# A change to a kernel

A Trainium2 kernel in Tile for eight cores. Each change is traced through the code before it is run; then its result is given, and at the end why.

## The inputs

From the reference program:

~~~python
kernel_name = 'mk_adj_preln_d2_adj_r2_bd4ff5'
~~~

The reference program's inputs, by name, type and shape, before any split over the cores:

~~~text
x: bfloat16 [16, 512, 128]
adj: bfloat16 [512, 512]
L0_gnn_Wg0: bfloat16 [128, 128]
L0_gnn_bg0: bfloat16 [128]
L0_gnn_Wg1: bfloat16 [128, 128]
L0_gnn_bg1: bfloat16 [128]
L0_gnn_Wih: bfloat16 [4, 512, 128]
L0_gnn_Whh: bfloat16 [4, 512, 128]
L0_gnn_bih: bfloat16 [4, 512]
L0_gnn_bhh: bfloat16 [4, 512]
L1_gnn_W1: bfloat16 [256, 128]
L1_gnn_b1: bfloat16 [256]
L1_gnn_g1: bfloat16 [256]
L1_gnn_be1: bfloat16 [256]
L1_gnn_W2: bfloat16 [128, 256]
L1_gnn_b2: bfloat16 [128]
L1_gnn_g2: bfloat16 [128]
L1_gnn_be2: bfloat16 [128]
~~~

## The kernel

This version passes the check below.

~~~python
import concourse.tile as tile
from concourse import bass, mybir
from concourse.masks import make_identity
BF = mybir.dt.bfloat16
F32 = mybir.dt.float32
ACT = mybir.ActivationFunctionType
ALU = mybir.AluOpType
AX = mybir.AxisListType
NB = 2
T = 512
D = 128
EPS = 1e-5
GROUPS = [list(range(8))]
SLOT_GATE = [1, 0, 2, 3]
def input_shard_spec() -> dict[str, tuple]:
    return {"x": (("core_a", "core_b", "hbm"), None, None)}
def kernel(tc: tile.TileContext, ins: dict, outs: list) -> None:
    nc = tc.nc
    out = outs[0]
    V, S, G, PE = nc.vector, nc.scalar, nc.gpsimd, nc.tensor
    with tc.sbuf_pool(name="cst", bufs=1) as cst, tc.sbuf_pool(name="wk", bufs=2) as wk, tc.psum_pool(
        name="ps", bufs=4
    ) as pp:
        def big():
            return pp.tile([128, 2, 512], F32, name="big")
        xt = cst.tile([128, NB, 4, D], BF, name="xt")
        nc.sync.dma_start(out=xt[:], in_=ins["x"][:].rearrange("b (p c) f -> p b c f", c=4))
        adj = cst.tile([128, 4, T], BF, name="adj")
        nc.scalar.dma_start(out=adj[:], in_=ins["adj"][:].rearrange("(i p) s -> p i s", p=128))
        wg = cst.tile([128, 2, D], BF, name="wg")
        nc.sync.dma_start(out=wg[:, 0, :], in_=ins["L0_gnn_Wg0"][:, :])
        nc.sync.dma_start(out=wg[:, 1, :], in_=ins["L0_gnn_Wg1"][:, :])
        wih = cst.tile([128, 4, 4, D], BF, name="wih")
        nc.scalar.dma_start(out=wih[:], in_=ins["L0_gnn_Wih"][:].rearrange("l (g p) h -> p l g h", p=128))
        whh = cst.tile([128, 3, 4, D], BF, name="whh")
        nc.sync.dma_start(out=whh[:], in_=ins["L0_gnn_Whh"][1:4].rearrange("l (g p) h -> p l g h", p=128))
        w1 = cst.tile([128, 2, D], BF, name="w1")
        nc.sync.dma_start(out=w1[:], in_=ins["L1_gnn_W1"][:].rearrange("(i p) d -> p i d", p=128))
        w2 = cst.tile([128, 256], BF, name="w2")
        nc.sync.dma_start(out=w2[:], in_=ins["L1_gnn_W2"][:, :])
        bgr = cst.tile([1, 2, D], BF, name="bgr")
        nc.sync.dma_start(out=bgr[:, 0, :], in_=ins["L0_gnn_bg0"][:].unsqueeze(0))
        nc.sync.dma_start(out=bgr[:, 1, :], in_=ins["L0_gnn_bg1"][:].unsqueeze(0))
        bl = cst.tile([4, 2, 4, D], BF, name="bl")
        nc.scalar.dma_start(out=bl[:, 0], in_=ins["L0_gnn_bih"][:].rearrange("l (g j) -> g l j", g=4))
        nc.scalar.dma_start(out=bl[:, 1], in_=ins["L0_gnn_bhh"][:].rearrange("l (g j) -> g l j", g=4))
        gb = cst.tile([128, 6], BF, name="gb")
        nc.sync.dma_start(out=gb[:, 0:2], in_=ins["L1_gnn_g1"][:].rearrange("(i p) -> p i", p=128))
        nc.sync.dma_start(out=gb[:, 2:4], in_=ins["L1_gnn_be1"][:].rearrange("(i p) -> p i", p=128))
        nc.sync.dma_start(out=gb[:, 4:5], in_=ins["L1_gnn_g2"][:].unsqueeze(1))
        nc.sync.dma_start(out=gb[:, 5:6], in_=ins["L1_gnn_be2"][:].unsqueeze(1))
        identf = cst.tile([128, 128], F32, name="identf")
        make_identity(nc, identf[:])
        ident = cst.tile([128, 128], BF, name="ident")
        V.tensor_copy(ident[:], identf[:])
        idh = cst.tile([128, 128], BF, name="idh")
        V.tensor_scalar(idh[:], identf[:], 0.5, None, ALU.mult)
        idq = cst.tile([128, 128], BF, name="idq")
        V.tensor_scalar(idq[:], identf[:], 0.25, None, ALU.mult)
        neghalf = cst.tile([128, 8], F32, name="neghalf")
        G.memset(neghalf[:], -0.5)
        ones = cst.tile([128, 512], BF, name="ones")
        G.memset(ones[:], 1.0)
        onehot = cst.tile([4, 4, 256], BF, name="onehot")
        for s in range(4):
            g = SLOT_GATE[s]
            V.tensor_copy(onehot[:, s, :], ident[0:4, g : g + 1].to_broadcast([4, 256]))
        bscale = cst.tile([4, 1], F32, name="bscale")
        V.tensor_scalar(bscale[:], identf[0:4, 2:3], 0.5, 0.5, ALU.mult, ALU.add)
        bias = cst.tile([4, 4, D], BF, name="bias")
        blf = cst.tile([4, 4, D], F32, name="blf")
        V.tensor_tensor(blf[:], bl[:, 0], bl[:, 1], ALU.add)
        V.tensor_scalar(bias[:], blf[:], bscale[:], None, ALU.mult)
        def rstd_of(st, n, extra=None):
            mv = wk.tile([128, n, 2], F32, name="mv")
            for k in range(n):
                V.bn_aggr(mv[:, k, :], st[:, k, :])
            ve = wk.tile([128, n], F32, name="ve")
            V.tensor_scalar(ve[:], mv[:, :, 1], EPS, None, ALU.add)
            r = wk.tile([128, n], F32, name="rstd")
            G.tensor_tensor(r[:], ve[:], neghalf[:, 0:n], ALU.pow)
            return mv, r
        h0 = cst.tile([128, NB, 4, D], BF, name="h0")
        for b in range(NB):
            st = wk.tile([128, 4, 6], F32, name="st")
            for c in range(4):
                V.bn_stats(st[:, c, :], xt[:, b, c, :])
            mv, r = rstd_of(st, 4)
            for c in range(4):
                V.tensor_scalar(h0[:, b, c, :], xt[:, b, c, :], mv[:, c, 0:1], r[:, c : c + 1], ALU.subtract, ALU.mult)
            V.tensor_scalar(h0[:, b], h0[:, b], 0.0, None, ALU.max)
        adjT = cst.tile([128, 4, T], BF, name="adjT")
        for cc in range(2):
            ps = big()
            for c2 in range(2):
                c = 2 * cc + c2
                for i in range(4):
                    PE.matmul(ps[:, c2, 128 * i : 128 * i + 128], lhsT=adj[:, i, c::4], rhs=ident[:], start=True, stop=True)
            S.activation(adjT[:, 2 * cc : 2 * cc + 2, :], ps[:], ACT.Copy)
        ps = big()
        for c in range(4):
            PE.matmul(ps[0:1, 0, :], lhsT=ones[:, 0:1], rhs=adjT[:, c, :], start=c == 0, stop=c == 3)
        rsum = cst.tile([1, T], BF, name="rsum")
        V.tensor_copy(rsum[:], ps[0:1, 0, :])
        wihT = cst.tile([128, 4, 4, D], BF, name="wihT")
        whhT = cst.tile([128, 3, 4, D], BF, name="whhT")
        def wtrans(dst, src, hh):
            ps = big()
            for s in range(4):
                g = SLOT_GATE[s]
                m = (idh if g == 2 else idq) if hh else (ident if g == 2 else idh)
                PE.matmul(ps[:, 0, 128 * s : 128 * s + 128], lhsT=src[:, g, :], rhs=m[:], start=True, stop=True)
            S.activation(dst.rearrange("p s j -> p (s j)"), ps[:, 0, :], ACT.Copy)
        wtrans(wihT[:, 0], wih[:, 0], False)
        hA = [cst.tile([128, T], BF, name=f"hA{b}") for b in range(NB)]
        for b in range(NB):
            ps = big()
            for c in range(4):
                PE.matmul(ps[:, 0, :], lhsT=h0[:, b, c, :], rhs=adjT[:, c, :], start=c == 0, stop=c == 3)
            ag = wk.tile([128, T], BF, name="ag")
            V.tensor_copy(ag[:], ps[:, 0, :])
            ps2 = big()
            PE.matmul(ps2[:, 0, :], lhsT=bgr[:, 0, :], rhs=rsum[:], start=True, stop=False)
            PE.matmul(ps2[:, 0, :], lhsT=wg[:, 0, :], rhs=ag[:], start=False, stop=True)
            h1 = wk.tile([128, T], BF, name="h1")
            S.activation(h1[:], ps2[:, 0, :], ACT.Relu)
            ps3 = big()
            for c in range(4):
                PE.matmul(ps3[:, 0, 128 * c : 128 * c + 128], lhsT=h1[:, c::4], rhs=wg[:, 1, :], start=True, stop=True)
            m1 = wk.tile([128, 4, D], BF, name="m1")
            V.tensor_copy(m1[:].rearrange("p c f -> p (c f)"), ps3[:, 0, :])
            ps4 = big()
            PE.matmul(ps4[:, 0, :], lhsT=bgr[:, 1, :], rhs=rsum[:], start=True, stop=False)
            for c in range(4):
                PE.matmul(ps4[:, 0, :], lhsT=m1[:, c, :], rhs=adjT[:, c, :], start=False, stop=c == 3)
            S.activation(hA[b][:], ps4[:, 0, :], ACT.Relu)
        for l in range(1, 4):
            wtrans(wihT[:, l], wih[:, l], True)
            wtrans(whhT[:, l - 1], whh[:, l - 1], True)
        ps = big()
        w1T = cst.tile([128, 2, D], BF, name="w1T")
        w2T = cst.tile([128, 2, D], BF, name="w2T")
        for i in range(2):
            PE.matmul(ps[:, 0, 128 * i : 128 * i + 128], lhsT=w1[:, i, :], rhs=ident[:], start=True, stop=True)
        for i in range(2):
            PE.matmul(ps[:, 0, 256 + 128 * i : 384 + 128 * i], lhsT=w2[:, 128 * i : 128 * i + 128], rhs=ident[:], start=True, stop=True)
        V.tensor_copy(w1T[:].rearrange("p i f -> p (i f)"), ps[:, 0, 0:256])
        V.tensor_copy(w2T[:].rearrange("p i f -> p (i f)"), ps[:, 0, 256:512])
        def step(l, x_ap, h_ap, C, N, W, out_ap, nm):
            first = h_ap is None
            slots = [1, 2, 3] if first else [0, 1, 2, 3]
            s0 = slots[0]
            ps = big()
            pv = ps[:].rearrange("p a n -> p (a n)")[:, 0 : 4 * W].rearrange("p (s n) -> p s n", s=4)
            perbank = 512 // W
            for a in range(4 // perbank):
                lo, hi = max(a * perbank, s0), (a + 1) * perbank
                PE.matmul(pv[:, lo:hi, 0:N], lhsT=bias[:, l, :], rhs=onehot[:, lo:hi, 0:N], start=True, stop=False, skip_group_check=True)
            for s in slots:
                PE.matmul(pv[:, s, 0:N], lhsT=wihT[:, l, s, :], rhs=x_ap, start=False, stop=first, skip_group_check=True)
            if not first:
                for s in slots:
                    PE.matmul(pv[:, s, 0:N], lhsT=whhT[:, l - 1, s, :], rhs=h_ap, start=False, stop=True, skip_group_check=True)
            t = wk.tile([128, 4, W], BF, name="t" + nm)
            S.activation(t[:, s0:4, 0:N], pv[:, s0:4, 0:N], ACT.Tanh)
            Cn = wk.tile([128, W], BF, name="C" + nm)
            if first:
                V.scalar_tensor_tensor(Cn[:, 0:N], t[:, 1, 0:N], 1.0, t[:, 2, 0:N], ALU.add, ALU.mult)
            else:
                u = wk.tile([128, W], BF, name="u" + nm)
                V.scalar_tensor_tensor(u[:, 0:N], t[:, 1, 0:N], 1.0, t[:, 2, 0:N], ALU.add, ALU.mult)
                v = wk.tile([128, W], BF, name="v" + nm)
                V.scalar_tensor_tensor(v[:, 0:N], t[:, 0, 0:N], 1.0, C[:, 0:N], ALU.add, ALU.mult)
                V.scalar_tensor_tensor(Cn[:, 0:N], v[:, 0:N], 0.5, u[:, 0:N], ALU.mult, ALU.add)
            tcn = wk.tile([128, W], BF, name="k" + nm)
            S.activation(tcn[:, 0:N], Cn[:, 0:N], ACT.Tanh, scale=0.5)
            V.scalar_tensor_tensor(out_ap, t[:, 3, 0:N], 1.0, tcn[:, 0:N], ALU.add, ALU.mult)
            return Cn
        hB = [cst.tile([128, T], BF, name=f"hB{b}") for b in range(NB)]
        hD = [cst.tile([128, 128], BF, name=f"hD{b}") for b in range(NB)]
        for half in range(2):
            for b in range(NB):
                sl = slice(256 * half, 256 * half + 256)
                step(0, hA[b][:, sl], None, None, 256, 256, hB[b][:, sl], f"p1{b}")
        for l, win, N, W in ((1, 2, 256, 256), (2, 3, 170, 256), (3, 4, 128, 128)):
            Cs = [None, None]
            hs = [None, None]
            for j in range(win):
                for b in range(NB):
                    xin = hB[b][:, j : win * (N - 1) + j + 1 : win]
                    last = j == win - 1
                    if not last:
                        hn = wk.tile([128, W], BF, name=f"h{l}{b}")
                        hout = hn[:, 0:N]
                    else:
                        hout = xin if l < 3 else hD[b][:]
                    Cs[b] = step(l, xin, hs[b], Cs[b], N, W, hout, f"{l}{b}")
                    hs[b] = hout
        cs = wk.tile([128, 4], F32, name="rs")
        dg = wk.tile([128, 4], F32, name="dg")
        junk = wk.tile([128, 128], F32, name="junk")
        V.tensor_reduce(cs[:], adj[:], AX.X, ALU.add)
        for i in range(4):
            V.tensor_tensor(junk[:], adj[:, i, 128 * i : 128 * i + 128], identf[:], ALU.mult)
            V.tensor_reduce(dg[:, i : i + 1], junk[:], AX.X, ALU.add)
        ps = big()
        for j in range(4):
            for i in range(4):
                PE.matmul(ps[:, 0, j : j + 1], lhsT=adj[:, i, 128 * j : 128 * j + 128], rhs=ones[:, 0:1], start=i == 0, stop=i == 3)
        deg = wk.tile([128, 4], F32, name="deg")
        V.tensor_tensor(deg[:], ps[:, 0, 0:4], cs[:], ALU.add)
        V.tensor_tensor(deg[:], deg[:], dg[:], ALU.subtract)
        V.tensor_scalar(deg[:], deg[:], 1.0, None, ALU.add)
        dinv = cst.tile([128, 4], F32, name="dinv")
        G.tensor_tensor(dinv[:], deg[:], neghalf[:, 0:4], ALU.pow)
        ps = big()
        dgm = wk.tile([128, 4, 128], F32, name="dgm")
        for i in range(4):
            V.tensor_scalar(dgm[:, i, :], identf[:], dinv[:, i : i + 1], None, ALU.mult)
        onesf = cst.tile([128, 1], F32, name="onesf")
        G.memset(onesf[:], 1.0)
        for i in range(4):
            PE.matmul(ps[0:1, 0, 128 * i : 128 * i + 128], lhsT=onesf[:], rhs=dgm[:, i, :], start=True, stop=True)
        drow = wk.tile([1, 512], F32, name="drow")
        V.tensor_copy(drow[:], ps[0:1, 0, :])
        ps = big()
        for c in range(4):
            PE.matmul(ps[:, 0, c : c + 1], lhsT=drow[0:1, c::4], rhs=onesf[0:1, :], start=True, stop=True)
        dinvc = cst.tile([128, 4], F32, name="dinvc")
        V.tensor_copy(dinvc[:], ps[:, 0, 0:4])
        an = wk.tile([128, 4, T], BF, name="an")
        for i in range(4):
            V.tensor_scalar(an[:, i, :], adj[:, i, :], dinv[:, i : i + 1], None, ALU.mult)
            V.scalar_tensor_tensor(
                an[:, i, 128 * i : 128 * i + 128], identf[:], dinv[:, i : i + 1], an[:, i, 128 * i : 128 * i + 128], ALU.mult, ALU.add
            )
        ahT = cst.tile([128, 4, T], BF, name="ahT")
        for cc in range(2):
            ps = big()
            for c2 in range(2):
                c = 2 * cc + c2
                for i in range(4):
                    PE.matmul(ps[:, c2, 128 * i : 128 * i + 128], lhsT=an[:, i, c::4], rhs=ident[:], start=True, stop=True)
            V.tensor_copy(ahT[:, 2 * cc : 2 * cc + 2, :], ps[:])
        x2 = cst.tile([128, NB, 4, D], F32, name="x2")
        f = cst.tile([128, NB, 4, D], BF, name="f")
        for b in range(NB):
            ps = big()
            for c in range(4):
                src = hB[b][:, c::4] if c < 3 else hD[b][:]
                PE.matmul(ps[:, 0, 128 * c : 128 * c + 128], lhsT=src, rhs=idh[:], start=True, stop=True)
            V.tensor_tensor(x2[:, b].rearrange("p c f -> p (c f)"), ps[:, 0, :], xt[:, b].rearrange("p c f -> p (c f)"), ALU.add)
            st = wk.tile([128, 4, 6], F32, name="st")
            for c in range(4):
                V.bn_stats(st[:, c, :], x2[:, b, c, :])
            mv, r = rstd_of(st, 4)
            r2 = wk.tile([128, 4], F32, name="r2")
            V.tensor_tensor(r2[:], r[:], dinvc[:], ALU.mult)
            for c in range(4):
                V.tensor_scalar(f[:, b, c, :], x2[:, b, c, :], mv[:, c, 0:1], r2[:, c : c + 1], ALU.subtract, ALU.mult)
            V.tensor_scalar(f[:, b], f[:, b], 0.0, None, ALU.max)
        st1 = cst.tile([128, 2, NB, 6], F32, name="st1")
        zps = []
        for b in range(NB):
            ps = big()
            for c in range(4):
                PE.matmul(ps[:, 0, :], lhsT=f[:, b, c, :], rhs=ahT[:, c, :], start=c == 0, stop=c == 3)
            ag = wk.tile([128, T], BF, name="ag")
            S.activation(ag[:], ps[:, 0, :], ACT.Copy)
            z = big()
            for i in range(2):
                PE.matmul(z[:, i, :], lhsT=w1T[:, i, :], rhs=ag[:], start=True, stop=True)
            for i in range(2):
                V.bn_stats(st1[:, i, b, :], z[:, i, :])
            zps.append(z)
        def exchange(mine, n, nm):
            every = cst.tile([128, 8, n], F32, name="every" + nm)
            with tc.collective(replica_groups=GROUPS, shared_outs=[every[:]], sems=1) as cc:
                (recv,) = cc.sems
                inc = cc.remote_dma_broadcast_einops(every[:], mine, remote_sem=recv, repeat="R p f -> S p R f")
                cc.wait_inc(recv, inc, acquire=[every[:]])
            return every
        ev1 = exchange(st1[:].rearrange("p i b k -> p (i b k)"), 24, "1")
        def bn_coef(recs, gcol, bcol, nm):
            n = len(recs)
            mv = wk.tile([128, n, 2], F32, name="bmv" + nm)
            for i, rec in enumerate(recs):
                tmp = wk.tile([128, 16, 6], F32, name="btmp")
                V.tensor_copy(tmp[:].rearrange("p (r b) k -> p r b k", b=2), rec)
                V.bn_aggr(mv[:, i, :], tmp[:].rearrange("p r k -> p (r k)"))
            ve = wk.tile([128, n], F32, name="bve" + nm)
            V.tensor_scalar(ve[:], mv[:, :, 1], EPS, None, ALU.add)
            rr = wk.tile([128, n], F32, name="brr" + nm)
            G.tensor_tensor(rr[:], ve[:], neghalf[:, 0:n], ALU.pow)
            sc = wk.tile([128, n], F32, name="bsc" + nm)
            V.tensor_tensor(sc[:], rr[:], gcol, ALU.mult)
            sh = wk.tile([128, n], F32, name="bsh" + nm)
            V.tensor_tensor(sh[:], mv[:, :, 0], sc[:], ALU.mult)
            V.tensor_tensor(sh[:], bcol, sh[:], ALU.subtract)
            return sc, sh
        e1 = ev1[:].rearrange("p r (i b k) -> p r i b k", i=2, b=NB)
        sc1, sh1 = bn_coef([e1[:, :, i] for i in range(2)], gb[:, 0:2], gb[:, 2:4], "1")
        st2 = cst.tile([128, NB, 6], F32, name="st2")
        ops = []
        for b in range(NB):
            hh = wk.tile([128, 2, T], BF, name="hh")
            for i in range(2):
                S.activation(hh[:, i, :], zps[b][:, i, :], ACT.Relu, bias=sh1[:, i : i + 1], scale=sc1[:, i : i + 1])
            po = big()
            for i in range(2):
                PE.matmul(po[:, 0, :], lhsT=w2T[:, i, :], rhs=hh[:, i, :], start=i == 0, stop=i == 1)
            V.bn_stats(st2[:, b, :], po[:, 0, :])
            ops.append(po)
        ev2 = exchange(st2[:].rearrange("p b k -> p (b k)"), 12, "2")
        e2 = ev2[:].rearrange("p r (b k) -> p r b k", b=NB)
        sc2, sh2 = bn_coef([e2], gb[:, 4:5], gb[:, 5:6], "2")
        y = cst.tile([128, NB, 4, D], BF, name="y")
        for b in range(NB):
            yT = wk.tile([128, T], BF, name="yT")
            S.activation(yT[:], ops[b][:, 0, :], ACT.Identity, bias=sh2[:], scale=sc2[:])
            ps = big()
            for c in range(4):
                PE.matmul(ps[:, 0, 128 * c : 128 * c + 128], lhsT=yT[:, c::4], rhs=ident[:], start=True, stop=True)
            V.tensor_tensor(y[:, b].rearrange("p c f -> p (c f)"), ps[:, 0, :], x2[:, b].rearrange("p c f -> p (c f)"), ALU.add)
        yall = cst.tile([128, 8, NB * 4 * D], BF, name="yall")
        with tc.collective(replica_groups=GROUPS, shared_outs=[yall[:]], sems=1) as cc:
            (recv,) = cc.sems
            inc = cc.remote_dma_broadcast_einops(
                yall[:], y[:].rearrange("p b c f -> p (b c f)"), remote_sem=recv, repeat="R p f -> S p R f"
            )
            cc.wait_inc(recv, inc, acquire=[yall[:]])
        nc.sync.dma_start(
            out=out[:].rearrange("(r b) (p c) f -> p r b (c f)", r=8, c=4),
            in_=yall[:].rearrange("p r (b e) -> p r b e", b=NB),
        )
~~~

## The check

Each version is built for the chip and then run in the instruction-level simulator with its race detector on. The run must end, and the outputs must be finite and agree with the reference within bounds. A version can fail by a data race, a semaphore race, a deadlock, NaN or inf, wrong values, a read of memory that it has not written, or a refusal by the build. The simulator fills memory that was never written with NaN and refuses most reads of bytes that still belong to an earlier tile. Tile gives a tile its slot at its first write; tiles of one tag take their slots in the order in which the code first writes them, while other ready work may be reordered; a deadlock over slots is found when the kernel is built.

## Change 1, to the kernel above

~~~diff
--- before.py
+++ after.py
@@ -1,5 +1,6 @@
 import concourse.tile as tile
 from concourse import bass, mybir
+from concourse.libnrt import PhysicalAddress, get_dma_mask_from_physical, logical_to_physical_core_id
 from concourse.masks import make_identity
 BF = mybir.dt.bfloat16
 F32 = mybir.dt.float32
@@ -323,13 +324,32 @@
                 PE.matmul(ps[:, 0, 128 * c : 128 * c + 128], lhsT=yT[:, c::4], rhs=ident[:], start=True, stop=True)
             V.tensor_tensor(y[:, b].rearrange("p c f -> p (c f)"), ps[:, 0, :], x2[:, b].rearrange("p c f -> p (c f)"), ALU.add)
         yall = cst.tile([128, 8, NB * 4 * D], BF, name="yall")
+        ov = out[:].rearrange("(r b) (p c) f -> p r b (c f)", r=8, c=4)
         with tc.collective(replica_groups=GROUPS, shared_outs=[yall[:]], sems=1) as cc:
             (recv,) = cc.sems
-            inc = cc.remote_dma_broadcast_einops(
-                yall[:], y[:].rearrange("p b c f -> p (b c f)"), remote_sem=recv, repeat="R p f -> S p R f"
-            )
-            cc.wait_inc(recv, inc, acquire=[yall[:]])
-        nc.sync.dma_start(
-            out=out[:].rearrange("(r b) (p c) f -> p r b (c f)", r=8, c=4),
-            in_=yall[:].rearrange("p r (b e) -> p r b e", b=NB),
-        )
+            for arm in tc.SwitchCoreId([mybir.EngineType.Pool, mybir.EngineType.SP]):
+                lg = arm.logical
+                rank = lg % 8
+                node = arm.node_id_4
+                if rank == 0:
+                    n = 0
+                    for r in range(1, 8):
+                        ps_ = logical_to_physical_core_id(lg + r, node, trn_type="TRN2")
+                        n += bin(get_dma_mask_from_physical(ps_, arm.pa.phys)).count("1")
+                    cc.wait_entry_barrier(synchronizes=[yall[:]])
+                    cc.wait_inc(recv, n, acquire=[yall[:]])
+                    nc.sync.dma_start(
+                        out=ov[:, 1:8], in_=yall[:, 1:8].rearrange("p r (b e) -> p r b e", b=NB)
+                    )
+                else:
+                    p0 = logical_to_physical_core_id(lg - rank, node, trn_type="TRN2")
+                    pa = PhysicalAddress.from_phys(p0, node_id=node)
+                    cc.remote_dma(
+                        yall[:, rank, :],
+                        y[:].rearrange("p b c f -> p (b c f)"),
+                        remote_sem=recv,
+                        pid=pa.pnc,
+                        routing_id=pa.rid,
+                        dma_engine_mask=get_dma_mask_from_physical(arm.pa.phys, p0),
+                    )
+        nc.scalar.dma_start(out=ov[:, 0], in_=y[:].rearrange("p b c f -> p b (c f)"))
~~~

### Trace

**Step 1. Hunks.**
- Hunk 1 adds an import of `PhysicalAddress`, `get_dma_mask_from_physical` and `logical_to_physical_core_id`. It touches no memory.
- Hunk 2a adds `ov`, a view of `out` as `p r b (c f)`. It moves no data.
- Hunk 2b removes the broadcast of `y`, its `inc`, the wait on every core, and the full store on `nc.sync`.
- Hunk 2c adds `tc.SwitchCoreId([Pool, SP])`. Rank 0 takes an entry-barrier wait, a wait for `n` on `recv`, and a store of `ov[:, 1:8]`. Every other rank makes one `remote_dma` of `y` into `yall[:, rank, :]`.
- Hunk 2d adds a store of `ov[:, 0]` from `y` on `nc.scalar`, on every core.
- No PSUM bank, pool tag or shape changes. `yall` keeps 8 × 1024 × 2 = 16384 bytes per partition.

**Step 2. Shapes and dtypes.**
`out` is viewed as r=8, b=2, p=128, c=4, f=128, so (16, 512, 128). `(c f)` is contiguous in DRAM because c steps 128 elements.
`ov[:, 1:8]` is [128, 7, 2, 512]. `yall[:, 1:8]` is [128, 7, 1024], and `(b e)` with b=2 gives [128, 7, 2, 512], which matches.
`ov[:, 0]` is [128, 2, 512], and `y` as `p b (c f)` is the same.
The remote source `p (b c f)` is [128, 1024], and `yall[:, rank, :]` is [128, 1024]. Both are BF, as before.
On the SBUF side dim 0 is the partition and later dims stay in the row, which the Trainium skill's SBUF page requires. All shapes close.

**Step 3. Which rank writes which slot?**
Rank 1 sends to `yall[:, 1, :]`, rank 4 to `yall[:, 4, :]`, rank 7 to `yall[:, 7, :]`. Target: `lg - rank` is the group's core 0.
In the removed code the pattern `R p f -> S p R f` put sender R in slot R, and the old store mapped slot r to batches 2r and 2r+1. The new slots keep this.
Slot 0 of `yall` is written by nobody. Is it read? The only reader is `yall[:, 1:8]`, so no. Batches 0 and 1 come from rank 0's own `y` through `ov[:, 0]`. On rank 0 the reads are fully covered.

**Step 4. The semaphore count.**
The rank 0 loop runs r = 1..7. At r=1 the sender is core `lg+1`, and the mask comes from (sender physical, own physical). At r=4 it is core `lg+4`; at r=7, `lg+7`.
The sender's call is `get_dma_mask_from_physical(arm.pa.phys, p0)`: source first, destination second. The argument order is the same on both sides and the function is the same, so the masks agree.
`n` is the sum of seven popcounts. Does a masked send raise the semaphore once per engine in the mask? The Trainium skill's DMA page says that each participating engine's last descriptor is a strongly ordered +1, landing after that engine's data. A total of one per engine over the mask fits that.
The builder's own rule for `remote_dma` is not printed, so this rests on the mechanism.
An excess would hang rank 0, and a shortage would race with the store. No printed line shows either.

**Step 5. Can the wait pass early through mixed increments?**
Seven senders share `recv`. Intermediate values say nothing about which sender has landed, but the wait is for the whole total. Each sender sends once, so `n` is reached only when every engine of every sender has posted. The DMA page's hazard of two streams sharing one semaphore concerns a wait for less than the sum of what is in flight. That does not occur here.

**Step 6. Readiness of the destination.**
Could a sender write rank 0's `yall` before rank 0 owns those bytes? `yall` is in `cst`, `bufs=1`, is named in `shared_outs`, and has no earlier contents under that tag.
Rank 0 sends nothing, so it has no send to carry the entry barrier. The line `cc.wait_entry_barrier(synchronizes=[yall[:]])` supplies it explicitly before the wait on `recv`. The sender's side of the barrier lies in the collective and `remote_dma`, which is not printed.
Every core enters `tc.collective` with `sems=1`, so a core missing from the barrier is not visible.

**Step 7. Engines in the switch and order.**
The switch covers Pool and SP. `nc.sync.dma_start` is on SP, which is included. The engine that issues `remote_dma` is not named in the call; Pool is the likely one. The `nc.scalar` store lies outside the switch, so ACT needs no arm.
Is rank 0's store ordered after the receive? `acquire=[yall[:]]` makes the wait the writer of `yall`, and the store reads `yall`, so Tile draws the edge.
Both readers of `y` follow the two `V.tensor_tensor` writes of `y[:, b]` by tracked dependencies. Two readers do not conflict.

**Step 8. Removed waits.**
The removed `wait_inc` ran on all cores. Non-zero ranks now read nothing from their own `yall`, so they have nothing to acquire. `y` is never rewritten, so an outstanding send cannot lose its source. No later tile reuses these `cst` slots.

**Step 9. Two stores to `out`.**
On rank 0, SP writes batches 2..15 and ACT writes batches 0 and 1. They are disjoint in DRAM, so their lack of mutual order is harmless.
If `out` were one buffer for eight cores, the passing code's eight full stores would already overlap with nothing ordering them. The passing result therefore points to one `out` per core.

**Step 10. The other cores' `out`.**
Rank 3 now writes its own `y` into batches 0 and 1 and leaves 2..15 unwritten. Its copy is wrong and partly NaN. Does the check read it?
The printed text gives an input shard for `x` only, and no line says which core's output is compared. If every copy is compared, rank 1 fails with NaN. If core 0's copy stands for a replicated output, nothing is lost.
The design gathers to rank 0 alone and lets other ranks put their block in slot 0, which makes sense only under the second reading. This remains the chief risk.

**Step 11. Weighing.**
Core 0's output is complete, correctly placed and ordered. The riskiest new access is SP's read of `yall[:, 1:8]`, closed by `cc.wait_inc(recv, n, acquire=[yall[:]])` with matching masks.
The remaining doubts are the unprinted increment rule and the comparison of other cores' copies; the latter would show as NaN. The forecast is a pass, with moderate confidence.

Verdict before the run: it passes the check (chance of passing: 66 in 100).

### Result

The version passed the check.

## Why change 1 passed

A near version read memory that it had not written, or went out of bounds:

~~~text
concourse.bass_interp.WorkerFailure: Worker process crashed during simulation: 2 (exit code 1), 3 (exit code 1), 4 (exit code 1), 5 (exit code 1), 6 (exit code 1), 7 (exit code 1)
Worker 2 raised RuntimeError: Attempt to read data for sbuf tensor yall_970 (id: 202) accessed memory that's uninitialized
(The other workers' errors are in this exception's `raised`, and on stderr.)
~~~

From that version to this one:

~~~diff
--- before.py
+++ after.py
@@ -328,5 +328,5 @@
         with tc.collective(replica_groups=GROUPS, shared_outs=[yall[:]], sems=1) as cc:
             (recv,) = cc.sems
-            for arm in tc.SwitchCoreId([mybir.EngineType.Pool]):
+            for arm in tc.SwitchCoreId([mybir.EngineType.Pool, mybir.EngineType.SP]):
                 lg = arm.logical
                 rank = lg % 8
@@ -339,4 +339,7 @@
                     cc.wait_entry_barrier(synchronizes=[yall[:]])
                     cc.wait_inc(recv, n, acquire=[yall[:]])
+                    nc.sync.dma_start(
+                        out=ov[:, 1:8], in_=yall[:, 1:8].rearrange("p r (b e) -> p r b e", b=NB)
+                    )
                 else:
                     p0 = logical_to_physical_core_id(lg - rank, node, trn_type="TRN2")
@@ -351,3 +354,2 @@
                     )
         nc.scalar.dma_start(out=ov[:, 0], in_=y[:].rearrange("p b c f -> p b (c f)"))
-        nc.sync.dma_start(out=ov[:, 1:8], in_=yall[:, 1:8].rearrange("p r (b e) -> p r b e", b=NB))
~~~

The easiest place to break it is the store that reads `yall[:, 1:8]`. With the broadcast gone, only rank 0 receives those slots: each other rank sends its `y` to `yall[:, rank, :]` on core 0. Their own `yall` is therefore never written.

In the passing version the store stands in the `rank == 0` arm, after `cc.wait_inc(recv, n, acquire=[yall[:]])`, and `mybir.EngineType.SP` is in the switch list because the store is issued from `nc.sync`. The seven senders cover slots 1 to 7, and slot 0 of `out` comes from the local `y` through `ov[:, 0]`. The `cc.wait_inc` line itself holds no engine; its `acquire` holds that read until the arm's count `n` has come.

The near version differs only in that the same store stood after the join and SP was absent from the switch. Every core then ran it. The message says that worker 2's read of an SBUF tensor, `yall_970`, "accessed memory that's uninitialized", and lists workers 2 to 7. It is silent on worker 8, whose `yall` is equally unwritten; why is not shown. The announced count could not help: a read after the join waits for the largest count over the arms, but the join pads the other cores up to it, so their read goes ahead although no data goes to those cores. That a version can fail by a read of never-written bytes is stated with the check, and the message shows this read refused. The pass settles nothing about the chip.

The trace in hindsight. The forecast was right. Step 8 decided it: "Non-zero ranks now read nothing from their own `yall`", with Step 3 covering slots 1 to 7 on rank 0.

False words: Step 8, "The removed `wait_inc` ran on all cores", and Step 1, "the wait on every core": by default it executes nothing; it only declares a count that the core's later reads and writes of `yall` wait for. The conclusions stand.

Steps 4 and 6 rested on unprinted rules of `remote_dma` and of the entry barrier, and Step 10 on which copy is compared. The pass shows that `n` was met, that the detector reported nothing, and that unwritten batches 2 to 15 on other ranks did not fail the check.

To carry over. When a broadcast becomes a gather to one core, check that every read of the gathered buffer stands in that core's arm, since the other cores' copies are no longer written.
